# A change to a kernel

A Trainium2 kernel in Tile for eight cores. Each change is traced through the code before it is run; then its result is given, and at the end why.

## The inputs

From the reference program:

~~~python
kernel_name = 'mk_macaron_d1_jaxref_r4_767e16'
_drawn_inputs = setup_float32
def setup_float32(seed: int=0):
    np.random.seed(seed)
    _w = jnp.asarray
    def _L0_attn_setup():
        import jax, jax.numpy as jnp
        import numpy as np
        EMBED = 256
        HEADS = 16
        key = jax.random.key(0)
        ks = jax.random.split(key, 6)
        N, S = (1, 1024)
        half = EMBED // 2
        x = jax.random.normal(ks[0], (N, S, EMBED), dtype=jnp.float32)
        Wq = jax.random.normal(ks[1], (half, half), dtype=jnp.float32) * 0.02
        Wk = jax.random.normal(ks[2], (half, half), dtype=jnp.float32) * 0.02
        Wv = jax.random.normal(ks[3], (half, half), dtype=jnp.float32) * 0.02
        Wo = jax.random.normal(ks[4], (EMBED, half), dtype=jnp.float32) * 0.02
        bo = jnp.zeros((EMBED,), dtype=jnp.float32)
        return {'x': x, 'Wq': Wq, 'Wk': Wk, 'Wv': Wv, 'Wo': Wo, 'bo': bo}
    _L0_attn_in = _L0_attn_setup()
    def _L0_ffn_setup():
        import jax, jax.numpy as jnp
        import numpy as np
        B, N, D = (4, 512, 256)
        SPARSITY = 0.01
        key = jax.random.key(0)
        k1, k2, k3 = jax.random.split(key, 3)
        x = jax.random.normal(k1, (B, N, D), dtype=jnp.float32)
        spatial = jax.random.normal(k2, (D, D), dtype=jnp.float32) * 0.02
        freq = jnp.fft.fft(spatial, axis=-1)
        k = int(D * SPARSITY)
        mag = jnp.abs(freq)
        kth = jax.lax.top_k(mag, k)[0][:, -1:]
        w_sparse = jnp.where(mag >= kth, freq, 0.0 + 0j)
        bias = jax.random.normal(k3, (D,), dtype=jnp.float32) * 0.01
        return {'x': x, 'w_freq_real': jnp.real(w_sparse).astype(jnp.float32), 'w_freq_imag': jnp.imag(w_sparse).astype(jnp.float32), 'bias': bias}
    _L0_ffn_in = _L0_ffn_setup()
    _d = {'L0_attn_x': _L0_attn_in['x'], 'L0_attn_Wq': _L0_attn_in['Wq'], 'L0_attn_Wk': _L0_attn_in['Wk'], 'L0_attn_Wv': _L0_attn_in['Wv'], 'L0_attn_Wo': _L0_attn_in['Wo'], 'L0_attn_bo': _L0_attn_in['bo'], 'L0_ffn_w_freq_real': _L0_ffn_in['w_freq_real'], 'L0_ffn_w_freq_imag': _L0_ffn_in['w_freq_imag'], 'L0_ffn_bias': _L0_ffn_in['bias']}
    _x0 = _d['L0_attn_x']
    _d['L0_attn_x'] = jax.random.normal(jax.random.fold_in(jax.random.key(0), 1), (8, 512, 256), dtype=_x0.dtype)
    del _x0
    return _d
def setup_float32(seed=0):
    import zlib
    import numpy as np
    out = dict(_drawn_inputs(seed))
    spreads = {'L0_attn_bo': (0.0, 0.1)}
    factors = {'L0_attn_Wq': 8.0,
     'L0_attn_Wk': 8.0,
     'L0_attn_Wv': 8.0,
     'L0_attn_Wo': 8.0,
     'L0_ffn_bias': 6.884}
    for name, (base, spread) in spreads.items():
        noise = np.random.default_rng([zlib.crc32(name.encode()), seed]).standard_normal(out[name].shape)
        drawn = base * np.exp(spread * noise) if base else spread * noise
        out[name] = jnp.asarray(drawn.astype(out[name].dtype))
    for name, factor in factors.items():
        out[name] = (out[name] * factor).astype(out[name].dtype)
    return out
def setup_inputs():
    return {k: jnp.asarray(v).astype(jnp.bfloat16) for k, v in setup_float32(0).items()}
~~~

## The kernel

This version passes the check below.

~~~python
import numpy as np
import ml_dtypes
import concourse.bass as bass
import concourse.tile as tile
from concourse import mybir
BF = mybir.dt.bfloat16
F32 = mybir.dt.float32
ALU = mybir.AluOpType
ACTF = mybir.ActivationFunctionType
PSUM = bass.MemoryType.PSUM
S, D, HD = 512, 256, 128
EPS = 1e-5
BANK = 2048
SAFE_LO, SAFE_HI = 2.0**-90, 2.0**90
def input_shard_spec():
    return {"L0_attn_x": (("core_a", "core_b", "hbm"), None, None)}
def _dft_table():
    n = np.arange(256)
    th = 2.0 * np.pi * ((n[:128, None] * n[None, :]) % 256) / 256.0
    c, s = np.cos(th), np.sin(th)
    cz = c.copy()
    cz[0] = 0.0
    (ce, co), (se, so), (ze, zo) = ((m[:, 0::2], m[:, 1::2]) for m in (c, s, cz))
    return np.concatenate([ce, se, -ce, co, so, -co, -so, ze, zo], axis=1).astype(ml_dtypes.bfloat16)
def _small_table():
    p = np.arange(128)
    diags = [np.diag(((p % 32) // 8 == j).astype(np.float64)) for j in range(4)]
    rows = np.zeros((128, 256))
    rows[0, :] = 0.5
    rows[1, 128:] = 1.0
    first = np.zeros((128, 256))
    first[0, :] = 1.0
    return np.concatenate([np.eye(128), rows, first] + diags, axis=1).astype(ml_dtypes.bfloat16)
def kernel(tc, ins, outs):
    nc = tc.nc
    x_in, out = ins["L0_attn_x"], outs[0]
    dft = nc.inline_tensor(_dft_table(), "dft_table")
    small = nc.inline_tensor(_small_table(), "small_table")
    head_rows = nc.inline_tensor(np.repeat(np.eye(16), 8, axis=0).astype(np.float32), "head_rows")
    groups = [list(range(8))]
    ET = mybir.EngineType
    with (
        tc.sbuf_pool(name="const", bufs=1) as cp,
        tc.sbuf_pool(name="work", bufs=1) as wp,
        tc.sbuf_pool(name="ptiles", bufs=10) as pp,
        tc.sbuf_pool(name="tail", bufs=2) as tp,
        tc.sbuf_pool(name="exact", bufs=1) as xp,
        tc.tile_pool(name="psum", bufs=1, space=PSUM) as ps,
        tc.manual_schedule(engines={ET.PE, ET.Activation, ET.DVE, ET.Pool}),
    ):
        def bank(name, b, shape, dtype=F32):
            return ps.tile(shape, dtype, name=name, offset=b * BANK)
        nc.scalar.preload_act_table_set("natural_log_exp_and_others")
        cs = cp.tile([128, 9, 128], BF, name="cs")
        w = [cp.tile([128, 2, D], BF, name=f"w{i}") for i in range(2)]
        xs = [cp.tile([128, 2, D], BF, name=f"xs{h}") for h in range(2)]
        sm = cp.tile([128, 1152], BF, name="sm")
        rows = cp.tile([128, D], BF, name="rows")
        warm = cp.tile([128, 512], BF, name="warm")
        nc.vector.memset(warm[:], 0.0)
        nc.vector.memset(rows[:], 0.0)
        xv = x_in[0].rearrange("(t p) d -> p t d", p=128)
        dfv = dft.rearrange("p (b c) -> p b c", c=128)
        nc.sync.dma_start(out=w[0][:], in_=ins["L0_ffn_w_freq_real"].rearrange("(t p) o -> p t o", p=128))
        nc.scalar.dma_start(out=w[1][:], in_=ins["L0_ffn_w_freq_imag"].rearrange("(t p) o -> p t o", p=128))
        nc.sync.dma_start(out=cs[:, 0:3, :], in_=dfv[:, 0:3, :])
        nc.scalar.dma_start(out=cs[:, 3:6, :], in_=dfv[:, 3:6, :])
        nc.scalar.dma_start(out=xs[0][:], in_=xv[:, 0:2, :])
        nc.sync.dma_start(out=sm[:, 0:640], in_=small[:, 0:640])
        nc.scalar.dma_start(out=xs[1][:], in_=xv[:, 2:4, :])
        nc.sync.dma_start(out=cs[:, 6:9, :], in_=dfv[:, 6:9, :])
        nc.gpsimd.dma_start(out=rows[0:1, :], in_=ins["L0_ffn_bias"][None, :])
        nc.gpsimd.dma_start(out=rows[1:2, :], in_=ins["L0_attn_bo"][None, :])
        wqkv = cp.tile([128, 3, HD], BF, name="wqkv")
        for i, n in enumerate(["L0_attn_Wq", "L0_attn_Wk", "L0_attn_Wv"]):
            nc.gpsimd.dma_start(out=wqkv[:, i, :], in_=ins[n][:, :])
        bo_c = cp.tile([128, 2], BF, name="bo_c")
        nc.gpsimd.dma_start(out=bo_c[:], in_=ins["L0_attn_bo"].rearrange("(t p) -> p t", p=128))
        nc.sync.dma_start(out=sm[:, 640:1152], in_=small[:, 640:1152])
        wo = cp.tile([128, 2, HD], BF, name="wo")
        nc.sync.dma_start(out=wo[:], in_=ins["L0_attn_Wo"].rearrange("(t p) h -> p t h", p=128))
        bias_b = cp.tile([128, D], BF, name="bias_b")
        nc.sync.dma_start(out=bias_b[:], in_=ins["L0_ffn_bias"][None, :].to_broadcast((128, D)))
        ident = sm[:, 0:128]
        selectors = (sm[:, 128:256], sm[:, 256:384])
        first_row = sm[:, 384:640]
        diags = sm[:, 640:1152]
        eps_t = cp.tile([128, 1], F32, name="eps_t")
        nc.vector.memset(eps_t[:], EPS)
        nhalf = cp.tile([128, 2], F32, name="nhalf")
        nc.vector.memset(nhalf[:], -0.5)
        off = cp.tile([128, 128], BF, name="off")
        off_last = cp.tile([128, 64], BF, name="off_last")
        ones = cp.tile([128, 128], BF, name="ones")
        nc.vector.memset(ones[:], 1.0)
        mean = cp.tile([128, 128], BF, name="mean")
        nc.vector.memset(mean[:], 1.0 / 256)
        rowc = cp.tile([128, D], BF, name="rowc")
        nc.vector.memset(rowc[:], 0.0)
        vm = [cp.tile([128, 4, 2, HD], BF, name=f"vm{i}") for i in range(2)]
        om = cp.tile([128, 4, HD], BF, name="om")
        for i in range(2):
            nc.vector.memset(vm[i][:], 0.0)
        nc.vector.memset(om[:], 0.0)
        for j in range(4):
            nc.vector.memset(om[:, j, :].rearrange("p (c e) -> p c e", e=32)[:, :, 8 * j : 8 * j + 8], 1.0)
        hb = cp.tile([128, D], F32, name="hb")
        z1 = [wp.tile([128, D], BF, name=f"z1_{t}") for t in range(4)]
        z1t = [wp.tile([128, 2, 256], BF, name=f"z1t{h}") for h in range(2)]
        mm_w = [wp.tile([128, D], BF, name=f"mm_w{i}") for i in range(2)]
        womat = wp.tile([128, 2 * D], BF, name="womat")
        wqm = wp.tile([128, 512], BF, name="wqm")
        wkvt = wp.tile([128, 2, HD], BF, name="wkvt")
        mmc = [wp.tile([128, D], BF, name=f"mmc{i}") for i in range(2)]
        fold = [[wp.tile([128, D], BF, name=f"fold{i}{e}") for e in range(2)] for i in range(2)]
        xc = [wp.tile([128, D], BF, name=f"xc{t}") for t in range(4)]
        sq = [wp.tile([128, 2, 128], BF, name=f"sq{t}") for t in range(2)] + [wp.tile([128, 2, 256], BF, name="sq2")]
        rsb = [wp.tile([128, 128], F32, name=f"rsb{i}") for i in range(2)]
        bo_f = cp.tile([128, 2], F32, name="bo_f")
        nm1 = [wp.tile([128, 2], F32, name=f"nm1_{h}") for h in range(2)]
        xtb = [wp.tile([128, 2, 256], BF, name=f"xtb{h}") for h in range(2)]
        ones_f = cp.tile([128, 128], F32, name="ones_f")
        nc.gpsimd.memset(ones_f[:], 1.0)
        pks0 = wp.tile([128, 128], F32, name="pks0")
        ve2 = wp.tile([128, 2], F32, name="ve2")
        rs2 = wp.tile([128, 2], F32, name="rs2")
        diag2 = [wp.tile([128, 128], F32, name=f"diag2{n}") for n in range(2)]
        negm = wp.tile([1, 1], F32, name="negm")
        m256 = cp.tile([1, 128], F32, name="m256")
        nc.gpsimd.memset(m256[:], -256.0)
        rmf = wp.tile([128, 3], F32, name="rmf")
        rm = wp.tile([128, 2], BF, name="rm")
        xm = wp.tile([128, 4], F32, name="xm")
        junk0 = wp.tile([1, D], BF, name="junk0")
        at = [wp.tile([128, 512], BF, name=f"at{i}") for i in range(2)]
        x1ct = wp.tile([128, 2, S], BF, name="x1ct")
        z2t = [wp.tile([128, n], BF, name=f"z2t_{i}") for i, n in enumerate((128, 128, 256))]
        kt_s = [wp.tile([128, n], BF, name=f"kt_{i}") for i, n in enumerate((128, 128, 256))]
        qm = [wp.tile([128, 4, 128], BF, name=f"qm{b}") for b in range(4)]
        mv1 = [wp.tile([128, 2, 2], F32, name=f"mv1_{h}") for h in range(2)]
        rs1 = [wp.tile([128, 2], F32, name=f"rs1_{h}") for h in range(2)]
        def z2t_of(t):
            return z2t[t][:] if t < 2 else z2t[2][:, (t - 2) * 128 : (t - 1) * 128]
        def k_of(t):
            return kt_s[t][:] if t < 2 else kt_s[2][:, (t - 2) * 128 : (t - 1) * 128]
        def rstd(dst, var, on_act=True):
            if on_act:
                nc.scalar.activation(dst, var, ACTF.Ln, bias=eps_t[0 : dst.shape[0], :])
                nc.scalar.activation(dst, dst, ACTF.Exp, scale=-0.5)
            else:
                nc.gpsimd.tensor_scalar(out=dst, in0=var, scalar1=EPS, scalar2=1.0, op0=ALU.add, op1=ALU.mult)
                nc.gpsimd.tensor_tensor(out=dst, in0=dst, in1=nhalf[0 : dst.shape[0], 0 : dst.shape[1]], op=ALU.pow)
        def stats(dst, src, name):
            st = wp.tile([128, 6], F32, name=name)
            nc.vector.bn_stats(out=st[:], in_=src)
            return lambda: nc.vector.bn_aggr(out=dst, in_=st[:])
        def xhat(t):
            h, n = divmod(t, 2)
            nc.vector.tensor_scalar(
                out=z1[t][:], in0=xs[h][:, n, :], scalar1=mv1[h][:, n, 0:1], scalar2=rs1[h][:, n : n + 1],
                op0=ALU.subtract, op1=ALU.mult,
            )
        def mm(out_, lhsT, rhs, start, stop, **kw):
            nc.tensor.matmul(out_, lhsT=lhsT, rhs=rhs, start=start, stop=stop, skip_group_check=True, **kw)
        wps = bank("wps", 7, [128, 512])
        for _ in range(6):
            mm(wps[:], warm[:, 0:128], warm[:], True, True)
        for i in range(2):
            nc.vector.memset(w[i][0:1, 0, :], 0.0)
            for e, op in enumerate((ALU.add, ALU.subtract)):
                nc.vector.tensor_tensor(out=fold[i][e][:], in0=w[i][:, 0, :], in1=w[i][:, 1, :], op=op)
        nc.scalar.activation(junk0[:], rows[0:1, :], ACTF.Copy, scale=-1.0 / 256, accum_out=negm[:])
        nc.scalar.activation(rowc[0:1, :], rows[0:1, :], ACTF.Identity, bias=negm[:])
        pa = [bank(f"pa{i}", i, [128, 2, 256]) for i in range(2)]
        for e in range(2):
            for ot in range(2):
                mm(pa[ot][:, e, :], fold[0][e][:, ot * 128 : ot * 128 + 128], cs[:, 3 * e : 3 * e + 2, :], e == 0, False)
        for ot in range(2):
            for e in range(2):
                mm(
                    pa[ot][:, e, :], fold[1][e][:, ot * 128 : ot * 128 + 128], cs[:, 3 * e + 1 : 3 * e + 3, :],
                    False, True,
                )
        def heat(n, b, name):
            ph = bank(name, b, [128, 512])
            for _ in range(n):
                mm(ph[:], warm[:, 0:128], warm[:], True, True)
        heat(2, 2, "ph0")
        def ln1_stats(h):
            return [stats(mv1[h][:, n, :], xs[h][:, n, :], f"st1_{2 * h + n}") for n in range(2)]
        def ln1_neg(h):
            nc.vector.tensor_scalar(out=nm1[h][:], in0=mv1[h][:, :, 0], scalar1=-1.0, scalar2=None, op0=ALU.mult)
        def xcentred(t):
            h, n = divmod(t, 2)
            nc.gpsimd.tensor_scalar(
                out=xc[t][:], in0=xs[h][:, n, :], scalar1=nm1[h][:, n : n + 1], scalar2=1.0, op0=ALU.add, op1=ALU.mult
            )
        for ag in ln1_stats(0):
            ag()
        ln1_neg(0)
        xcentred(0)
        xcentred(1)
        nc.gpsimd.tensor_copy(out=bo_f[:], in_=bo_c[:])
        natural = [
            (at[ot][:].rearrange("p (c m t) -> p t c m", c=2, t=2), pa[ot][:].rearrange("p t (c m) -> p t c m", c=2))
            for ot in range(2)
        ]
        nc.scalar.copy(out=natural[0][0], in_=natural[0][1])
        nc.scalar.copy(out=natural[1][0][:, :, 0], in_=natural[1][1][:, :, 0])
        rstd(rs1[0][:], mv1[0][:, :, 1])
        nc.vector.tensor_copy(out=natural[1][0][:, :, 1], in_=natural[1][1][:, :, 1])
        xhat(0)
        xhat(1)
        def z1_transpose(h):
            pt = bank(f"pt{h}", 3 + 4 * h, [128, 4, 128], BF)
            for n in range(2):
                for dt in range(2):
                    nc.tensor.transpose(pt[:, 2 * dt + n, :], z1[2 * h + n][:, dt * 128 : dt * 128 + 128], ident)
            return [
                (z1t[h][:, :, n * 128 : n * 128 + 128], pt[:].rearrange("p (d n) f -> p n d f", d=2)[:, n])
                for n in range(2)
            ]
        pm = [bank(f"pm{i}", 4 + i, [128, D]) for i in range(2)]
        rhs2 = {(0, 0): cs[:, 7:9, :], (0, 1): cs[:, 1:5:3, :], (1, 0): cs[:, 0:6:5, :], (1, 1): cs[:, 1:7:5, :]}
        for n, (ot, ri) in enumerate([(0, 1), (0, 0), (1, 0), (1, 1)]):
            for jt in range(2):
                lo = ri * 256 + jt * 128
                mm(pm[jt][:], at[ot][:, lo : lo + 128], rhs2[ot, ri], n == 0, n == 3)
        z1c = z1_transpose(0)
        def m_evac(dst, jt, on_act):
            o_ = dst[jt][:].rearrange("p (m t) -> p t m", t=2)
            i_ = pm[jt][:].rearrange("p (t m) -> p t m", t=2)
            if on_act:
                nc.scalar.mul(out=o_, in_=i_, mul=0.5 / 256)
            else:
                nc.vector.tensor_scalar(out=o_, in0=i_, scalar1=0.5 / 256, scalar2=None, op0=ALU.mult)
        m_evac(mmc, 0, True)
        m_evac(mmc, 1, False)
        for o_, i_ in z1c:
            nc.scalar.copy(out=o_, in_=i_)
        pwq = bank("pwq", 2, [128, 512])
        mm(pwq[:], wqkv[:, 0, :], diags, True, True)
        pw = bank("pw", 1, [128, 256], BF)
        for i in range(2):
            nc.tensor.transpose(pw[:, i * 128 : i * 128 + 128], wqkv[:, 1 + i, :], ident)
        nc.scalar.copy(out=wkvt[:], in_=pw[:].rearrange("p (a b) -> p a b", a=2))
        ag1 = ln1_stats(1)
        for n in range(2):
            ag1[n]()
        nc.vector.tensor_copy(out=wqm[:, 0:256], in_=pwq[:, 0:256])
        rstd(rs1[1][:], mv1[1][:, :, 1], False)
        ln1_neg(1)
        nc.vector.tensor_copy(out=wqm[:, 256:512], in_=pwq[:, 256:512])
        xt = {}
        def xt_part(i, b, pre=(0, 1), main=True):
            tiles = [(0,), (1,), (2, 3)][i]
            h, cn = tiles[0] // 2, 128 * len(tiles)
            c0 = tiles[0] % 2 * 128
            if 0 in pre:
                xt[i] = bank(f"xt{i}", b, [128, 2, cn])
            for dt in pre:
                mm(xt[i][:, dt, :], rowc[:, dt * 128 : dt * 128 + 128], sm[:, 128 : 128 + cn], dt == 0, False)
                for m, t in enumerate(tiles):
                    mm(xt[i][:, dt, m * 128 : m * 128 + 128], xc[t][:, dt * 128 : dt * 128 + 128], ident, False, False)
            for dt in range(2 if main else 0):
                for kt in range(2):
                    mm(
                        xt[i][:, dt, :], mmc[kt][:, dt * 128 : dt * 128 + 128], z1t[h][:, kt, c0 : c0 + cn],
                        False, kt == 1,
                    )
        def square(i):
            nc.scalar.activation(sq[i][:], xt[i][:], ACTF.Square)
        def first_half(i):
            nc.vector.tensor_copy(out=xtb[0][:, 0, i * 128 : i * 128 + 128], in_=xt[i][:, 0, :])
        def second_half(i, eng):
            op = nc.scalar.copy if eng else nc.vector.tensor_copy
            op(out=xtb[0][:, 1, i * 128 : i * 128 + 128], in_=xt[i][:, 1, :])
        xt_part(0, 6)
        square(0)
        for jt in range(2):
            mm(pm[jt][:], at[0][:, jt * 128 : jt * 128 + 128], first_row, False, True)
        m_evac(mm_w, 0, True)
        first_half(0)
        xcentred(2)
        xt_part(1, 7)
        nc.vector.tensor_copy(out=xtb[0][:, :, 128:], in_=xt[1][:])
        nc.vector.tensor_tensor(out=sq[1][:], in0=xtb[0][:, :, 128:], in1=xtb[0][:, :, 128:], op=ALU.mult)
        pvar = bank("pvar", 0, [128, 256])
        for dt in range(2):
            mm(pvar[:, 0:128], mean[:], sq[0][:, dt, :], dt == 0, dt == 1)
        pq = [bank(f"pq0_{i}", 1 + i, [128, 2, 128]) for i in range(2)]
        pk = bank("pk0", 3, [128, 128])
        mm(pk[:], wkvt[:, 0, :], xtb[0][:, 0, 0:128], True, True)
        for i in range(2):
            for j in range(2):
                jj = 2 * i + j
                mm(pq[i][:, j, :], wqm[:, jj * 128 : jj * 128 + 128], xtb[0][:, 0, 0:128], j == 0, True)
        nc.scalar.activation(rsb[0][:], pvar[:, 0:128], ACTF.Ln, bias=eps_t[:])
        nc.scalar.copy(out=xtb[0][:, 1, 0:128], in_=xt[0][:, 1, :])
        nc.scalar.activation(rsb[0][:], rsb[0][:], ACTF.Exp, scale=-0.5)
        for dt in range(2):
            mm(pvar[:, 128:], mean[:], sq[1][:, dt, :], False, dt == 1)
        nc.scalar.copy(out=pks0[:], in_=pk[:])
        nc.gpsimd.tensor_tensor(out=kt_s[0][:], in0=pks0[:], in1=rsb[0][:], op=ALU.mult)
        m_evac(mm_w, 1, True)
        heat(1, 4, "ph2")
        pk1 = bank("pk1", 5, [128, 128])
        mm(pk1[:], wkvt[:, 0, :], xtb[0][:, 0, 128:], True, True)
        for i in range(2):
            nc.vector.tensor_tensor(
                out=qm[0][:, 2 * i : 2 * i + 2, :], in0=pq[i][:],
                in1=rsb[0][:].unsqueeze(1).to_broadcast((128, 2, 128)), op=ALU.mult,
            )
        xcentred(3)
        nc.scalar.activation(rsb[1][:], pvar[:, 128:], ACTF.Ln, bias=eps_t[:])
        nc.scalar.activation(rsb[1][:], rsb[1][:], ACTF.Exp, scale=-0.5)
        xhat(2)
        xhat(3)
        nc.vector.tensor_tensor(out=kt_s[1][:], in0=pk1[:], in1=rsb[1][:], op=ALU.mult)
        for i in (1, 0):
            nc.gpsimd.tensor_tensor(
                out=z2t[i][:], in0=xtb[0][:, 0, i * 128 : i * 128 + 128], in1=rsb[i][:], op=ALU.mult
            )
        groups_av = [(b, [k], b * 128, 128) for b, k in ((0, 0), (0, 1), (1, 0), (1, 1), (0, 2), (0, 3), (1, 2), (1, 3))]
        groups_av += [(2, [k], 256, 128) for k in range(4)] + [(3, [k], 384, 128) for k in range(2)]
        groups_av += [(3, [2, 3], q0, 64) for q0 in (448, 384)]
        sizes = [2] * 5 + [3] * 16 + [2] * 3
        first_bank = [0, 2, 0, 2, 4] + [0, 3] * 8 + [0, 2, 4]
        units = [range(sum(sizes[:u]), sum(sizes[: u + 1])) for u in range(len(sizes))]
        pts = {}
        def emit_e(u):
            nb = sizes[u]
            e = ps.tile([128, nb, 512], F32, name=f"e{u}", offset=first_bank[u] * BANK)
            for jh in range(2 if u == 0 else 0):
                for i, sb in enumerate(units[u]):
                    rsl = slice(32 * sb, 32 * sb + 32)
                    mm(
                        e[:, i, jh * 256 : jh * 256 + 256].rearrange("p (j q) -> p j q", j=2), kt_s[0][rsl, :],
                        qm[0][rsl, 2 * jh : 2 * jh + 2, :], jh == 0, True,
                    )
            for i, sb in enumerate(units[u] if u else ()):
                b, kts, q0, qn = groups_av[sb // 4]
                rsl = slice(32 * (sb % 4), 32 * (sb % 4) + 32)
                for n, kt in enumerate(kts):
                    mm(
                        e[:, i, n * 4 * qn : (n + 1) * 4 * qn].rearrange("p (j q) -> p j q", j=4), k_of(kt)[rsl, :],
                        qm[q0 // 128][rsl, :, q0 % 128 : q0 % 128 + qn], n == 0, True,
                    )
            p = pp.tile([128, 3, 512], BF, name="p", tag="p")
            pieces = 2 if u in (0, len(units) - 1) else 1
            for c in range(pieces):
                csl = slice(c * 512 // pieces, (c + 1) * 512 // pieces)
                nc.scalar.activation(p[:, 0:nb, csl], e[:, :, csl], ACTF.Exp, scale=0.25)
            for i, sb in enumerate(units[u]):
                pts[sb] = p[:, i, :]
        def emit_av(g, od, pieces=(0, 1), quarters=range(4)):
            b, kts, q0, qn = groups_av[g]
            c0 = q0 % 128
            for n, kt in enumerate(kts):
                if n not in pieces:
                    continue
                for j in range(4):
                    for kind in range(2):
                        for c in quarters:
                            csl = slice(32 * c, 32 * c + 32)
                            lhsT = vm[kt // 2][:, j, kt % 2, csl] if kind == 0 else om[:, j, csl]
                            lo = (n * 4 + j) * qn
                            mm(
                                od[csl, kind, c0 : c0 + qn], lhsT, pts[4 * g + c][:, lo : lo + qn],
                                b > 1 and kt == 0 and j == 0 and kind == 0, True, tile_position=(0, csl.start),
                            )
        def busy(od, n, start=False):
            for _ in range(n):
                mm(od, warm[:, 0:128], warm[:, 0:256], start, True)
        emit_e(0)
        emit_e(1)
        xt_part(2, 6, pre=(0,), main=False)
        z1c = z1_transpose(1)
        for o_, i_ in z1c:
            nc.vector.tensor_copy(out=o_, in_=i_)
        def values(i, b, more):
            pv_all = bank(f"pv{i}", b, [128, 260])
            pv = pv_all[:, 0:256].rearrange("p (t c) -> p t c", t=2)
            for t in range(2):
                mm(pv[:, t, :], z2t_of(2 * i + t), wkvt[:, 1, :], t == 0, True)
            rest = more(pv_all[:, 256:])
            for j in range(4):
                nc.vector.tensor_copy(
                    out=vm[i][:, j, :, :].rearrange("p t (c e) -> p (t c) e", e=32)[:, :, 8 * j : 8 * j + 8],
                    in_=pv.rearrange("p t (c e) -> p (t c) e", e=32)[:, :, 8 * j : 8 * j + 8],
                )
            rest()
        def with_bo(h):
            for dt in range(2):
                nc.gpsimd.tensor_scalar(
                    out=x1ct[:, dt, h * 256 : h * 256 + 256], in0=xtb[h][:, dt, :], scalar1=bo_f[:, dt : dt + 1],
                    scalar2=1.0, op0=ALU.add, op1=ALU.mult,
                )
        def queries(b, bk):
            pq_ = bank(f"pq{b}", bk, [128, 4, 128])
            for j in range(4):
                mm(pq_[:, j, :], wqm[:, j * 128 : j * 128 + 128], z2t_of(b), j == 0, True)
            nc.vector.tensor_copy(out=qm[b][:], in_=pq_[:])
        queries(1, 5)
        emit_e(2)
        xt_part(2, 6, pre=(1,))
        nc.vector.tensor_copy(out=xtb[1][:], in_=xt[2][:])
        nc.vector.tensor_tensor(out=sq[2][:], in0=xtb[1][:], in1=xtb[1][:], op=ALU.mult)
        emit_e(3)
        emit_e(4)
        pwm = bank("pwm", 7, [128, 2 * D])
        for et in range(2):
            mm(pwm[:, et * 128 : et * 128 + 128], wo[:, et, :], ident, et == 0, True)
        for et in range(2):
            mm(pwm[:, D:], wo[:, et, :], mm_w[et][:], False, et == 1)
        pkv = bank("pkv", 6, [128, 512])
        mm(pkv[:, 258:], warm[:, 0:128], warm[:, 0:254], True, True)
        pks = wp.tile([128, 256], F32, name="pks")
        mm(pkv[:, 0:256], wkvt[:, 0, :], xtb[1][:, 0, :], False, True)
        def second_half_3():
            pv = pkv[:, 256:258]
            for n in range(2):
                for dt in range(2):
                    mm(pv[:, n : n + 1], sq[2][:, dt, n * 128 : n * 128 + 128], mean[:, 0:1], False, dt == 1)
            nc.vector.tensor_scalar(out=ve2[:], in0=pv, scalar1=EPS, scalar2=None, op0=ALU.add)
            nc.gpsimd.tensor_tensor(out=rs2[:], in0=ve2[:], in1=nhalf[:], op=ALU.pow)
        def diagonals():
            for n in range(2):
                nc.vector.tensor_scalar(
                    out=diag2[n][:], in0=ident, scalar1=rs2[:, n : n + 1], scalar2=None, op0=ALU.mult
                )
        def second_half_4():
            prs = bank("prs", 7, [128, 256])
            for n in range(2):
                mm(prs[:, n * 128 : n * 128 + 128], ones_f[:], diag2[n][:], n == 0, True)
            nc.vector.tensor_tensor(out=kt_s[2][:], in0=pks[:], in1=prs[:], op=ALU.mult)
            nc.vector.tensor_tensor(out=z2t[2][:], in0=xtb[1][:, 0, :], in1=prs[:], op=ALU.mult)
        def norm(b, od, c0=0, qn=128, final=False):
            src_d, src_o = od[:, 1, c0 : c0 + qn], od[:, 0, c0 : c0 + qn]
            if not final:
                ods = tp.tile([128, 2, qn], F32, name="ods", tag=f"ods{qn}")
                nc.vector.tensor_copy(out=ods[:], in_=od[:, :, c0 : c0 + qn])
                src_d, src_o = ods[:, 1, :], ods[:, 0, :]
            rd = tp.tile([128, qn], F32, name="rd", tag=f"rd{qn}")
            nc.vector.reciprocal(out=rd[:], in_=src_d)
            att = tp.tile([128, qn], BF, name="att", tag=f"att{qn}")
            nc.vector.tensor_mul(out=att[:], in0=src_o, in1=rd[:])
            clamped = tp.tile([128, qn], F32, name="clamped", tag=f"clamped{qn}")
            nc.gpsimd.tensor_scalar(
                out=clamped[:], in0=rd[:], scalar1=SAFE_LO, scalar2=SAFE_HI, op0=ALU.max, op1=ALU.min
            )
            to = off_last[:] if final else off[:, 0:qn] if b == 0 else clamped[:]
            nc.gpsimd.tensor_tensor(out=to, in0=rd[:], in1=clamped[:], op=ALU.subtract)
            if b > 0 and not final:
                nc.gpsimd.tensor_tensor(out=off[:, 0:qn], in0=off[:, 0:qn], in1=clamped[:], op=ALU.add)
            return att
        pxs = {}
        def x1_rows(t, px, q0=0, qn=128, **kw):
            lo = t * 128 + q0
            for dt in range(2):
                mm(px[0][:, dt * 128 : dt * 128 + 128], x1ct[:, dt, lo : lo + qn], ident, dt == 0, False, **kw)
                mm(px[1], x1ct[:, dt, lo : lo + qn], mm_w[dt][:], False, False, **kw)
        parts = [(0, 128), (128, 128), (256, 128), (384, 128)]
        last = len(parts) - 1
        def new_px(i, bk):
            both = bank(f"px{i}", bk, [128, 2, D])
            pxs[i] = [both[:, n, :] for n in range(2)]
            x1_rows(i, pxs[i])
        def finish_a(i, att):
            for n in range(2):
                for a, lo, hi in att:
                    mm(pxs[i][n][lo:hi], a[:], womat[:, n * D : (n + 1) * D], False, True, **place(lo))
            st3, mv3, rs3 = (
                tp.tile([128, n], F32, name=f"{k}3", tag=f"{k}3") for k, n in (("st", 6), ("mv", 2), ("rs", 1))
            )
            x2h = tp.tile([128, D], F32, name="x2h", tag="x2h")
            nc.vector.bn_stats(out=st3[:], in_=pxs[i][0])
            nc.vector.bn_aggr(out=mv3[:], in_=st3[:])
            rstd(rs3[:], mv3[:, 1:2], i == last)
            nc.vector.scalar_tensor_tensor(
                out=x2h[:], in0=pxs[i][0], scalar=xm[:, i : i + 1], in1=hb[:], op0=ALU.add, op1=ALU.add
            )
            return i, rs3, x2h
        def place(lo):
            return {"tile_position": (0, lo)} if lo else {}
        evs = [wp.tile([128, 8, D + 2 * (i == last)], BF, name=f"ev{i}") for i in range(len(parts))]
        obs = [wp.tile([128, D + 2 * (i == last)], BF, name=f"ob{i}") for i in range(len(parts))]
        def send(i):
            ev, ob = evs[i], obs[i]
            step = 64 if i == last else 128
            for lo in range(0, 128, step):
                r = slice(lo, lo + step)
                sem = cc.sems[i + lo // step]
                inc = cc.remote_dma_broadcast_einops(ev[r], ob[r], remote_sem=sem, repeat="R p f -> S p R f")
                cc.wait_inc(sem, inc, acquire=[ev[r]])
                queue = nc.scalar if lo else nc.sync
                q0 = i * 128 + lo
                queue.dma_start(out=out[:, q0 : q0 + step, :].rearrange("r p d -> p r d"), in_=ev[r, :, 0:D])
        def core_flag():
            pf = bank("pf", 7, [128, 192])
            junk = wp.tile([128, 192], BF, name="junk")
            mm(pf[:, 0:128], ones[:], off[:], True, True)
            mm(pf[:, 128:192], ones[:], off_last[:], False, True)
            nc.scalar.activation(junk[:], pf[:], ACTF.Identity, accum_out=obs[last][:, D : D + 2].bitcast(F32))
        def finish_b(i, rs3, x2h):
            if i == last:
                core_flag()
            nc.vector.scalar_tensor_tensor(
                out=obs[i][:, 0:D], in0=pxs[i][1], scalar=rs3[:], in1=x2h[:], op0=ALU.mult, op1=ALU.add
            )
            send(i)
        def exchange(src, dst, repeat):
            with tc.collective(replica_groups=groups, shared_outs=[dst[:]], sems=1) as cc:
                (recv,) = cc.sems
                inc = cc.remote_dma_broadcast_einops(dst[:], src[:], remote_sem=recv, repeat=repeat)
                cc.wait_inc(recv, inc, acquire=[dst[:]])
        def exact():
            hm = xp.tile([128, 16], F32, name="hm")
            xob = xp.tile([128, 4, D], BF, name="xob")
            xev = xp.tile([128, 8, 4, D], BF, name="xev")
            nc.sync.dma_start(out=hm[:], in_=head_rows[:, :])
            qa = xp.tile([128, 4, 128], BF, name="qa")
            ka = xp.tile([128, S], BF, name="ka")
            vx = xp.tile([128, 4, HD], BF, name="vx")
            acc = xp.tile([128, 4, 128], F32, name="acc")
            qh = xp.tile([128, 4, 128], BF, name="qh")
            for i, (k0, kn) in enumerate(((0, 128), (128, 128), (256, 256))):
                nc.scalar.copy(out=ka[:, k0 : k0 + kn], in_=kt_s[i][:])
            nc.gpsimd.memset(acc[:], 0.0)
            for i in range(2):
                vi = vx[:, 2 * i : 2 * i + 2, :]
                nc.gpsimd.tensor_tensor(out=vi, in0=vm[i][:, 0, :, :], in1=vm[i][:, 1, :, :], op=ALU.add)
                for j in (2, 3):
                    nc.gpsimd.tensor_tensor(out=vi, in0=vi, in1=vm[i][:, j, :, :], op=ALU.add)
            for b in range(4):
                nc.gpsimd.tensor_tensor(out=qa[:, b, :], in0=qm[b][:, 0, :], in1=qm[b][:, 1, :], op=ALU.add)
                for j in (2, 3):
                    nc.gpsimd.tensor_tensor(out=qa[:, b, :], in0=qa[:, b, :], in1=qm[b][:, j, :], op=ALU.add)
            with tc.For_i(0, 16) as h:
                rows_h = hm[:, bass.ds(h, 1)]
                nc.vector.tensor_scalar(out=qh[:], in0=qa[:], scalar1=rows_h, scalar2=None, op0=ALU.mult)
                for b in range(4):
                    e = bank(f"xe{b}", b % 2, [128, S])
                    mm(e[:], qh[:, b, :], ka[:], True, True)
                    top = xp.tile([128, 1], F32, name=f"top{b}")
                    den = xp.tile([128, 1], F32, name=f"den{b}")
                    pe = xp.tile([128, S], F32, name=f"pe{b}")
                    pn = xp.tile([128, S], BF, name=f"pn{b}")
                    pnt = xp.tile([128, 4, 128], BF, name=f"pnt{b}")
                    nc.vector.tensor_reduce(out=top[:], in_=e[:], op=ALU.max, axis=mybir.AxisListType.X)
                    nc.vector.tensor_scalar(out=top[:], in0=top[:], scalar1=-0.25, scalar2=None, op0=ALU.mult)
                    nc.scalar.activation(pe[:], e[:], ACTF.Exp, bias=top[:], scale=0.25, accum_out=den[:])
                    nc.vector.reciprocal(out=den[:], in_=den[:])
                    nc.vector.tensor_scalar(out=pn[:], in0=pe[:], scalar1=den[:], scalar2=None, op0=ALU.mult)
                    pt_ = bank(f"xt{b}", 2 + b % 2, [128, 4, 128], BF)
                    for kt in range(4):
                        nc.tensor.transpose(pt_[:, kt, :], pn[:, kt * 128 : kt * 128 + 128], ident)
                    nc.vector.tensor_copy(out=pnt[:], in_=pt_[:])
                    po = bank(f"xo{b}", 4 + b % 2, [128, 128])
                    for kt in range(4):
                        mm(po[:], vx[:, kt, :], pnt[:, kt, :], kt == 0, kt == 3)
                    nc.vector.scalar_tensor_tensor(
                        out=acc[:, b, :], in0=po[:], scalar=rows_h, in1=acc[:, b, :], op0=ALU.mult, op1=ALU.add
                    )
            for b in range(4):
                att = xp.tile([128, 128], BF, name=f"xatt{b}")
                nc.vector.tensor_copy(out=att[:], in_=acc[:, b, :])
                px = bank(f"xpx{b}", 7, [128, 2, D])
                x1_rows(b, [px[:, i, :] for i in range(2)])
                for i in range(2):
                    mm(px[:, i, :], att[:], womat[:, i * D : (i + 1) * D], False, True)
                st = xp.tile([128, 6], F32, name=f"xst{b}")
                mv = xp.tile([128, 2], F32, name=f"xmv{b}")
                rs = xp.tile([128, 1], F32, name=f"xrs{b}")
                x2h = xp.tile([128, D], F32, name=f"xx2h{b}")
                nc.vector.bn_stats(out=st[:], in_=px[:, 0, :])
                nc.vector.bn_aggr(out=mv[:], in_=st[:])
                rstd(rs[:], mv[:, 1:2])
                nc.vector.scalar_tensor_tensor(
                    out=x2h[:], in0=px[:, 0, :], scalar=xm[:, b : b + 1], in1=hb[:], op0=ALU.add, op1=ALU.add
                )
                nc.vector.scalar_tensor_tensor(
                    out=xob[:, b, :], in0=px[:, 1, :], scalar=rs[:], in1=x2h[:], op0=ALU.mult, op1=ALU.add
                )
            exchange(xob, xev, "R p b f -> S p R b f")
            for b in range(4):
                nc.sync.dma_start(
                    out=out[:, b * 128 : b * 128 + 128, :].rearrange("r p d -> p r d"), in_=xev[:, :, b, :]
                )
        def half_of_bias():
            nc.gpsimd.tensor_scalar(out=hb[:], in0=bias_b[:], scalar1=0.5, scalar2=0.0, op0=ALU.mult, op1=ALU.add)
        def matrix_means(pv):
            for dt in range(2):
                mm(pv[:, dt : dt + 1], at[0][:, dt * 128 : dt * 128 + 128], first_row[:, 0:1], False, True)
            mm(pv[:, 2:3], m256[:], negm[:], False, True)
            def evac():
                nc.vector.tensor_scalar(out=rmf[:], in0=pv[:, 0:3], scalar1=0.5 / 256, scalar2=None, op0=ALU.mult)
                nc.gpsimd.tensor_copy(out=rm[:], in_=rmf[:, 0:2])
            return evac
        def row_means(pv):
            for t in range(4):
                h, n = divmod(t, 2)
                for dt in range(2):
                    mm(pv[:, t : t + 1], z1t[h][:, dt, n * 128 : n * 128 + 128], rm[:, dt : dt + 1], False, dt == 1)
            def evac():
                for h in range(2):
                    nc.vector.scalar_tensor_tensor(
                        out=xm[:, 2 * h : 2 * h + 2], in0=pv[:, 2 * h : 2 * h + 2], scalar=rmf[:, 2:3],
                        in1=mv1[h][:, :, 0], op0=ALU.add, op1=ALU.add,
                    )
            return evac
        for _ in range(2):
            mm(pkv[:, 258:], warm[:, 0:128], warm[:, 0:254], False, True)
        second_half_3()
        nc.vector.tensor_copy(out=pks[:], in_=pkv[:, 0:256])
        nc.vector.tensor_copy(out=womat[:], in_=pwm[:])
        od01 = bank("od01", 6, [128, 2, 2, 128])
        diagonals()
        emit_e(5)
        values(0, 6, matrix_means)
        emit_e(6)
        second_half_4()
        busy(od01[:, 0], 1, True)
        with tc.collective(replica_groups=groups, shared_outs=[ev[:] for ev in evs], sems=len(parts) + 1) as cc:
            emit_av(0, od01[:, 0])
            half_of_bias()
            emit_e(7)
            emit_av(1, od01[:, 0])
            with_bo(0)
            emit_e(8)
            emit_av(2, od01[:, 1])
            with_bo(1)
            emit_e(9)
            values(1, 7, row_means)
            emit_av(3, od01[:, 1])
            emit_e(10)
            queries(2, 7)
            emit_av(4, od01[:, 0])
            emit_e(11)
            queries(3, 7)
            emit_av(5, od01[:, 0])
            att0 = norm(0, od01[:, 0])
            emit_e(12)
            emit_av(6, od01[:, 1])
            emit_e(13)
            new_px(0, 7)
            half = finish_a(0, [(att0, 0, 128)])
            emit_e(14)
            emit_av(7, od01[:, 1])
            att1 = norm(1, od01[:, 1])
            finish_b(*half)
            emit_e(15)
            od2 = bank("od2", 6, [128, 2, 128])
            emit_av(8, od2)
            emit_e(16)
            emit_av(9, od2)
            emit_e(17)
            new_px(1, 7)
            half = finish_a(1, [(att1, 0, 128)])
            emit_e(18)
            emit_av(10, od2)
            emit_e(19)
            finish_b(*half)
            emit_av(11, od2)
            att2 = norm(2, od2)
            new_px(2, 7)
            emit_e(20)
            od3 = bank("od3", 6, [128, 2, 128])
            emit_av(12, od3)
            emit_e(21)
            half = finish_a(2, [(att2, 0, 128)])
            emit_e(22)
            emit_e(23)
            emit_av(13, od3)
            finish_b(*half)
            emit_av(14, od3)
            att3 = norm(3, od3, 64, 64)
            new_px(3, 0)
            emit_av(15, od3, quarters=(0, 1))
            for c in range(2):
                emit_av(15, od3, [c], (2, 3))
            att4 = norm(3, od3, 0, 64, True)
            finish_b(*finish_a(3, [(att3, 64, 128), (att4, 0, 64)]))
        flag = wp.tile([1, 1], F32, name="flag")
        nc.vector.tensor_reduce(
            out=flag[:], in_=evs[last][0:1, :, D : D + 2].bitcast(F32), op=ALU.add, axis=mybir.AxisListType.XY
        )
        unsafe = nc.values_load(
            flag[:].bitcast(mybir.dt.int32), skip_runtime_bounds_check_because="only compared with zero"
        )
        with tc.If(unsafe != 0, preferred_fallthrough_block=False):
            exact()
~~~

## The check

Each version is built for the chip and then run in the instruction-level simulator with its race detector on. The run must end, and the outputs must be finite and agree with the reference within bounds. A version can fail by a data race, a semaphore race, a deadlock, NaN or inf, wrong values, a read of memory that it has not written, or a refusal by the build. The simulator fills memory that was never written with NaN and refuses most reads of bytes that still belong to an earlier tile. Tile gives a tile its slot at its first write; tiles of one tag take their slots in the order in which the code first writes them, while other ready work may be reordered; a deadlock over slots is found when the kernel is built.

## Change 1, to the kernel above

~~~diff
--- before.py
+++ after.py
@@ -285,11 +285,11 @@
         xt_part(1, 7)
         nc.vector.tensor_copy(out=xtb[0][:, :, 128:], in_=xt[1][:])
         nc.vector.tensor_tensor(out=sq[1][:], in0=xtb[0][:, :, 128:], in1=xtb[0][:, :, 128:], op=ALU.mult)
-        pvar = bank("pvar", 0, [128, 256])
+        pvar = bank("pvar", 3, [128, 256])
         for dt in range(2):
             mm(pvar[:, 0:128], mean[:], sq[0][:, dt, :], dt == 0, dt == 1)
         pq = [bank(f"pq0_{i}", 1 + i, [128, 2, 128]) for i in range(2)]
-        pk = bank("pk0", 3, [128, 128])
+        pk = bank("pk0", 0, [128, 128])
         mm(pk[:], wkvt[:, 0, :], xtb[0][:, 0, 0:128], True, True)
         for i in range(2):
             for j in range(2):
@@ -331,14 +331,13 @@
         def emit_e(u):
             nb = sizes[u]
             e = ps.tile([128, nb, 512], F32, name=f"e{u}", offset=first_bank[u] * BANK)
-            for jh in range(2 if u == 0 else 0):
-                for i, sb in enumerate(units[u]):
-                    rsl = slice(32 * sb, 32 * sb + 32)
-                    mm(
-                        e[:, i, jh * 256 : jh * 256 + 256].rearrange("p (j q) -> p j q", j=2), kt_s[0][rsl, :],
-                        qm[0][rsl, 2 * jh : 2 * jh + 2, :], jh == 0, True,
-                    )
-            for i, sb in enumerate(units[u] if u else ()):
+            for c in range(4 if u < 2 else 0):
+                rsl = slice(32 * c, 32 * c + 32)
+                mm(
+                    e[:, c // 2, c % 2 * 256 : c % 2 * 256 + 256].rearrange("p (j q) -> p j q", j=2), kt_s[0][rsl, :],
+                    qm[0][rsl, 2 * u : 2 * u + 2, :], c % 2 == 0, True,
+                )
+            for i, sb in enumerate(units[u] if u > 1 else ()):
                 b, kts, q0, qn = groups_av[sb // 4]
                 rsl = slice(32 * (sb % 4), 32 * (sb % 4) + 32)
                 for n, kt in enumerate(kts):
@@ -347,13 +346,21 @@
                         qm[q0 // 128][rsl, :, q0 % 128 : q0 % 128 + qn], n == 0, True,
                     )
             p = pp.tile([128, 3, 512], BF, name="p", tag="p")
-            pieces = 2 if u in (0, len(units) - 1) else 1
+            pieces = 2 if u == len(units) - 1 else 1
             for c in range(pieces):
                 csl = slice(c * 512 // pieces, (c + 1) * 512 // pieces)
                 nc.scalar.activation(p[:, 0:nb, csl], e[:, :, csl], ACTF.Exp, scale=0.25)
             for i, sb in enumerate(units[u]):
-                pts[sb] = p[:, i, :]
-        def emit_av(g, od, pieces=(0, 1), quarters=range(4)):
+                if u < 2:
+                    for c in range(2 * i, 2 * i + 2):
+                        for j in range(2):
+                            pts[c, 0, 2 * u + j] = p[:, i, (c % 2 * 2 + j) * 128 : (c % 2 * 2 + j) * 128 + 128]
+                else:
+                    _, kts, _, qn = groups_av[sb // 4]
+                    for n in range(len(kts)):
+                        for j in range(4):
+                            pts[sb, n, j] = p[:, i, (n * 4 + j) * qn : (n * 4 + j + 1) * qn]
+        def emit_av(g, od, pieces=(0, 1), quarters=range(4), start=False):
             b, kts, q0, qn = groups_av[g]
             c0 = q0 % 128
             for n, kt in enumerate(kts):
@@ -364,10 +371,9 @@
                         for c in quarters:
                             csl = slice(32 * c, 32 * c + 32)
                             lhsT = vm[kt // 2][:, j, kt % 2, csl] if kind == 0 else om[:, j, csl]
-                            lo = (n * 4 + j) * qn
                             mm(
-                                od[csl, kind, c0 : c0 + qn], lhsT, pts[4 * g + c][:, lo : lo + qn],
-                                b > 1 and kt == 0 and j == 0 and kind == 0, True, tile_position=(0, csl.start),
+                                od[csl, kind, c0 : c0 + qn], lhsT, pts[4 * g + c, n, j],
+                                (b > 1 and kt == 0 or start) and j == 0 and kind == 0, True, tile_position=(0, csl.start),
                             )
         def busy(od, n, start=False):
             for _ in range(n):
@@ -402,8 +408,9 @@
                 mm(pq_[:, j, :], wqm[:, j * 128 : j * 128 + 128], z2t_of(b), j == 0, True)
             nc.vector.tensor_copy(out=qm[b][:], in_=pq_[:])
         queries(1, 5)
+        xt_part(2, 6, pre=(1,), main=False)
         emit_e(2)
-        xt_part(2, 6, pre=(1,))
+        xt_part(2, 6, pre=())
         nc.vector.tensor_copy(out=xtb[1][:], in_=xt[2][:])
         nc.vector.tensor_tensor(out=sq[2][:], in0=xtb[1][:], in1=xtb[1][:], op=ALU.mult)
         emit_e(3)
@@ -620,11 +627,10 @@
         values(0, 6, matrix_means)
         emit_e(6)
         second_half_4()
-        busy(od01[:, 0], 1, True)
         with tc.collective(replica_groups=groups, shared_outs=[ev[:] for ev in evs], sems=len(parts) + 1) as cc:
-            emit_av(0, od01[:, 0])
+            emit_e(7)
+            emit_av(0, od01[:, 0], start=True)
             half_of_bias()
-            emit_e(7)
             emit_av(1, od01[:, 0])
             with_bo(0)
             emit_e(8)
~~~

### Trace

**Step 1. The hunks in order.**
- `pvar` moves from bank 0 to bank 3, and `pk0` from bank 3 to bank 0.
- In `emit_e`, units 0 and 1 get a new matmul loop over `c` in 0..3. It writes `e[:, c // 2, c % 2 * 256 ...]` from rows `32*c` of `kt_s[0]` and `qm[0]`. Other units keep their loop.
- `pieces` for unit 0 drops from 2 to 1. `pts` is keyed by (sub-block, n, j) and holds slices.
- `emit_av` gains `start` and reads `pts[4 * g + c, n, j]`.
- `xt_part(2, ...)` is split around `emit_e(2)`. It touches bank 6.
- `busy(od01[:, 0], 1, True)` is removed, `emit_e(7)` moves ahead of `emit_av(0)`, and that call gets `start=True`. These touch bank 6, tag `p`, and banks 0 to 2.

**Step 2. The bank swap.** Who held bank 3 before `pvar`? It was `pt0`, from `z1_transpose(0)` with `3 + 4 * h`, and `nc.scalar.copy(out=o_, in_=i_)` drains it earlier. Who held bank 0 before `pk0`? It was `pa[0]`, drained by `nc.scalar.copy(out=natural[0][0], ...)`. The accesses are to tiles that Tile tracks, so the new writers wait on those readers.

Inside bank 3, `pvar[:, 0:128]` starts with `dt == 0`, which clears the bank's bits. `pvar[:, 128:]` then uses start False on clear bits and so overwrites first. `pk0` starts True in bank 0.

Afterwards `e0` takes banks 0 and 1. Its predecessors `pk0` and `pq0_0` are read by `nc.scalar.copy(out=pks0[:], in_=pk[:])` and the first `qm[0]` multiply. `e1` takes banks 2 and 3, whose predecessors `pq0_1` and `pvar` are read by the second `qm[0]` multiply and by the Ln into `rsb[1]`. All of these are emitted before `emit_e(0)`, so no cycle arises in program order. The swap lets `e0` start without waiting for the second Ln.

**Step 3. Layout of units 0 and 1.** Does the key map match the matmul columns?
- For u=0, c=0: bank slot 0, columns 0:256, holding j=0,1.
- For u=0, c=1: slot 0, columns 256:512.
- For c=2 and c=3: slot 1, the same column halves.

In `pts`, i=0 gives c=0,1 with offset `(c % 2 * 2 + j) * 128`, so c=1, j=1 reads 384:512. That is the column where `qm[0][rsl, 1]` landed. For u=1 the j index is `2 * u + j`, giving 2 and 3, and `qm[0][rsl, 2:4]` agrees. The values would be right if the writes land.

For other units, u=2 has sb 4 and 5, and `pts[4, 0, j]` is `p[:, 0, j*128:...]`. The last unit, u=23, has sb 62 and 63 with `kts` of length 2 and `qn` 64, so n=1, j=3 ends at 512. `emit_av(15)` asks for keys 60..63 with n=0,1, and these exist.

**Step 4. Which row tile writes which bank in the new loop?** The lines are `rsl = slice(32 * c, 32 * c + 32)` and the target `e[:, c // 2, ...]`. Each slot of `e` is 512 fp32, which is 2048 bytes, exactly one bank. For u=0:
- c=0: operands on partitions 0..31, so row tile 0; writes bank 0, columns 0:256, partitions 0..127, start True.
- c=1: operands on partitions 32..63, so row tile 32; writes bank 0, columns 256:512, partitions 0..127, start False.
- c=2: row tile 64; bank 1, columns 0:256, start True.
- c=3: row tile 96; bank 1, columns 256:512, start False.

For u=1 the same pairs fall on banks 2 and 3.

Are c=0 and c=1 ordered by anything beyond the PE queue? They are neighbours on PE, their operands have the same producers, and no instruction stands between them. Tile tracks two TensorE instructions on one bank by queue order only. The Trainium skill's PSUM page states that different row tiles cannot access the same bank at the same time and that software must synchronise them. It records a collision error at four or more fp32 columns per matmul. Here each matmul streams 256 columns.

Do the two truly overlap? The TensorE page of the Trainium skill says that matmuls on distinct row groups run concurrently, starting about 4 ns apart. Their ordered completion does not prevent overlapping writes. The disjoint columns do not help either, since the collision is per bank and quadrant.

The removed loop kept the row tile equal to the slot. In it, `e[:, i, ...]` took only rows `32 * sb`, with both `jh` halves in the same row tile. The retained loop for `u > 1` also gives each slot one `sb`, hence one row tile. The new loop therefore introduces two unsynchronised row tiles per bank, four times over (banks 0 to 3). Nothing in the printed lines closes this.

**Step 5. The removed `busy`.** It cleared the bits of bank 6 and wrote zeros. Does `start=True` replace it? For g=0, the condition `(b > 1 and kt == 0 or start) and j == 0 and kind == 0` holds for c=0..3. Each such matmul writes quadrant c only, clearing that quadrant's whole bank. The kind 1 write and all of `od01[:, 1]` later find clear bits and overwrite first. `emit_av(1)` has start False and accumulates. Each of these matmuls reads all 128 rows and sits in its own column quadrant, so row tiles are not involved. `norm` reads only written columns. The earlier holder of bank 6, `pv0`, is drained by the copies in `values(0, 6, ...)`.

**Step 6. Tag `p`.** With `emit_e(7)` ahead of `emit_av(0)`, tiles 0 to 7 are live, eight of `bufs=10`. Tile 8 follows `emit_av(1)`. No slot shortage appears. `e7` sits on banks 0 to 2, away from bank 6.

**Step 7. The split `xt_part`.** The call with `pre=(1,), main=False` skips the bank creation, because 0 is absent, and adds to `xt[2]` created earlier with `pre=(0,)`. The call with `pre=()` runs only the main loops for both dt. Its last `kt == 1` write precedes `nc.vector.tensor_copy(out=xtb[1][:], in_=xt[2][:])`. `emit_e(2)` between them uses banks 0 and 1. The sums are unchanged.

**Step 8. Weighing.** The bank swap, key map, start flags, pool depth and split call all close. The one open fault is met at the first two matmuls of `emit_e(0)`: row tiles 0 and 32 write bank 0 with no ordering across row tiles. The forecast is a reported PSUM bank conflict there. The remaining doubt is whether the detector models row-tile overlap; if it serialised PE, the values would be right.

Verdict before the run: it fails with a data race (chance of passing: 17 in 100).

### Result

The version failed with a data race.

~~~text
concourse.bass_interp.WorkerRaceCondition: Worker process crashed during simulation: 1 (exit code 1), 2 (exit code 1), 3 (exit code 1), 4 (exit code 1), 5 (exit code 1), 6 (exit code 1), 7 (exit code 1), 8 (exit code 1)
Worker 1 raised bass_rust.PsumBankConflict: PSUM bank conflict (core 0): PE WRITE(e0_371) and the earlier PE WRITE(e0_371) both use PSUM bank 0, partitions 0-31, and nothing orders them: the earlier instruction is PE instruction #122 and engine PE is only synchronized with PE instructions through #108. PSUM collision: two Tensor Engine matmuls from different row tiles (stationary operands at SBUF partitions 0 and 32, tiling mode 32x128) write the same PSUM bank quadrant (partitions 0-127 and 0-127) without ordering. The PE array runs different row tiles of one tiling mode concurrently; on trn2 [cut]
Prior Instruction I-372 :  PE Matmult wait:S[DVE_88]>=40 out=[dt.float32@e0_371_set:[[1024, 128], [1, 256]]] in=[dt.bfloat16@qm0_223_set:[[512, 32], [1, 256]], dt.bfloat16@kt_0_220_set:[[128, 32], [1, 128]]] start_tensor_calc=True stop_tensor_calc=True tile_size=(32, 128) tile_position=(0, 0) ldweights=False  layer=timed_kernel
Current Instruction I-373 :  PE Matmult out=[dt.float32@e0_371_set+256:[[1024, 128], [1, 256]]] in=[dt.bfloat16@qm0_223_set+16384:[[512, 32], [1, 256]], dt.bfloat16@kt_0_220_set+4096:[[128, 32], [1, 128]]] start_tensor_calc=False stop_tensor_calc=True tile_size=(32, 128) tile_position=(32, 0) ldweights=False  layer=timed_kernel
Prior Instruction Traceback:
File "kernel.py", line 381, in kernel
emit_e(0)
File "kernel.py", line 336, in emit_e
mm(
File "kernel.py", line 164, in mm
nc.tensor.matmul(out_, lhsT=lhsT, rhs=rhs, start=start, stop=stop, skip_group_check=True, **kw)
~~~

## Trying a fix

Step 4 found this: I-372 and I-373 are its `c=0` and `c=1`, row tiles (0, 0) and (32, 0), both in bank 0. The second needs an ordered predecessor. An Exp between them supplies that and keeps `e0` on the first half of `qm[0]`; banks 1 to 3 need the same.

~~~diff
--- before.py
+++ after.py
@@ -332,10 +332,4 @@
             nb = sizes[u]
             e = ps.tile([128, nb, 512], F32, name=f"e{u}", offset=first_bank[u] * BANK)
-            for c in range(4 if u < 2 else 0):
-                rsl = slice(32 * c, 32 * c + 32)
-                mm(
-                    e[:, c // 2, c % 2 * 256 : c % 2 * 256 + 256].rearrange("p (j q) -> p j q", j=2), kt_s[0][rsl, :],
-                    qm[0][rsl, 2 * u : 2 * u + 2, :], c % 2 == 0, True,
-                )
             for i, sb in enumerate(units[u] if u > 1 else ()):
                 b, kts, q0, qn = groups_av[sb // 4]
@@ -347,6 +341,12 @@
                     )
             p = pp.tile([128, 3, 512], BF, name="p", tag="p")
-            pieces = 2 if u == len(units) - 1 else 1
+            pieces = 2 if u < 2 or u == len(units) - 1 else 1
             for c in range(pieces):
+                for i in range(2 if u < 2 else 0):
+                    rsl = slice(64 * i + 32 * c, 64 * i + 32 * c + 32)
+                    mm(
+                        e[:, i, c * 256 : c * 256 + 256].rearrange("p (j q) -> p j q", j=2), kt_s[0][rsl, :],
+                        qm[0][rsl, 2 * u : 2 * u + 2, :], c == 0, True,
+                    )
                 csl = slice(c * 512 // pieces, (c + 1) * 512 // pieces)
                 nc.scalar.activation(p[:, 0:nb, csl], e[:, :, csl], ACTF.Exp, scale=0.25)
~~~

Each bank gets one row tile, then its Exp piece, then the other row tile. Tile makes the later PE write wait for the ACT read of the same bank, and that read waited for the first write. Columns and `pts` keys stay as they were. The waits form no cycle and no tile is added. The risk is that the bank-level wait is missing for disjoint columns, though `pvar` already follows that pattern, or that a later fault was hidden. Chance of passing: 88 in 100.

The patched version passed the check.

The run confirms that the patched version passes race detector and output comparison; it was not run on a chip. The patch cures the fault: in banks 0 to 3 a synchronised Exp read now stands between the two row tiles. It gives up issuing all four matmuls of a unit back to back, and the single Exp of units 0 and 1. The bank swap, `start=True` and split `xt_part` passed together, so none is proven alone.

## Why change 1 failed

The rule that decides the case is in the message and on the Trainium skill's PSUM page: different row tiles of one tiling mode run concurrently, and software must order their writes to one bank and quadrant. Before the change each slot of `e` took one sub-block, so both `jh` halves came from the same row tile. A chip would be harmed: that page measures error 1004 from four fp32 columns per matmul, and these stream 256.

The trace in hindsight. The forecast was right, and step 4 decided it: its table of row tile against bank for c=0..3 holds when recounted. The result settles step 8's doubt "whether the detector models row-tile overlap": it does. The build completed, so it found no slot deadlock, as step 6 expected. The failing run stopped at the first pair of `emit_e(0)`, so it did not test what follows. The patched version ran to the end and passed with the bank swap, key map, `start=True` and split `xt_part` in place, which agrees with steps 2, 3, 5 and 7, though it tests them only together.

To carry over. When a change repacks matmuls that use fewer than 128 rows, tabulate the operands' start partition against the output bank for each matmul, and check that no bank and quadrant receives unordered writes from two row tiles of one tiling mode, even at disjoint columns.
